# Reordering edges whose receivers are not sorted: who fills the ordered attribute table, and kernel inputs fed in shuffled order

A Trainium2 kernel in raw Bass, reviewed for correctness before it was run.

## The reference

~~~python
import numpy as np
import jax
import jax.numpy as jnp
def _softmax(x, axis=-1):
    return jax.nn.softmax(x, axis=axis)
def _gelu(x):
    return jax.nn.gelu(x, approximate=True)
def _silu(x):
    return jax.nn.silu(x)
def _sigmoid(x):
    return jax.nn.sigmoid(x)
def _layernorm(x, axis=-1, eps=1e-05):
    m = jnp.mean(x, axis=axis, keepdims=True)
    v = jnp.var(x, axis=axis, keepdims=True)
    return (x - m) / jnp.sqrt(v + eps)
def _scatter_add(tgt, idx, src, axis=0):
    return tgt.at[idx].add(src)
def _segment_sum(src, seg, n):
    return jax.ops.segment_sum(src, seg, n)
kernel_name = 'mk_gnn_resnorm_d2_gnn_r64_eb349b'
def setup_inputs(seed: int=0):
    np.random.seed(seed)
    _w = jnp.asarray
    def _rec_inputs():
        import jax
        import jax.numpy as jnp
        _gk = jax.random.key(seed)
        x = -0.0003713 + 1 * jax.random.normal(jax.random.fold_in(_gk, 1), (50000, 256), jnp.float32)
        src = jax.random.randint(jax.random.fold_in(_gk, 2), (12500,), 0, 50000, jnp.int32)
        dst = jnp.minimum((50000 * jax.random.uniform(jax.random.fold_in(_gk, 3), (12500,)) ** 2.0).astype(jnp.int32), 49999)
        _o = jnp.argsort(dst, stable=True)
        src = src[_o]
        dst = dst[_o]
        edge_attr_64 = -8.4373e-05 + 1.00001 * jax.random.normal(jax.random.fold_in(_gk, 12), (12500, 64), jnp.float32)
        edge_weight = jax.random.uniform(jax.random.fold_in(_gk, 14), (12500,), jnp.float32, 0.0, 0.999998)
        node_type_100 = jax.random.randint(jax.random.fold_in(_gk, 15), (50000,), 0, 100, jnp.int32)
        return (x, src, dst, edge_attr_64, edge_weight, node_type_100)
    x, src, dst, edge_attr_64, edge_weight, node_type_100 = _rec_inputs()
    def _L0_gnn_setup():
        import jax, jax.numpy as jnp
        import numpy as np
        N = 50000
        M = 12500
        H = 8
        DK = 32
        DV = 32
        DE = 256
        INV_SQRT_DK = float(1.0 / np.sqrt(DK))
        key = jax.random.key(seed)
        k0, k1, k2, k3 = jax.random.split(key, 4)
        x = jax.random.normal(k0, (N, DE), dtype=jnp.float32)
        edge_index = jax.random.randint(k1, (2, M), 0, N, dtype=jnp.int64)
        qkv_out = (2 * DK + DV) * H
        W_qkv = jax.random.normal(k2, (qkv_out, DE), dtype=jnp.float32) / np.sqrt(DE).astype(np.float32)
        b_qkv = jnp.zeros((qkv_out,), dtype=jnp.float32)
        W_ff = jax.random.normal(k3, (DE, DV * H), dtype=jnp.float32) / np.sqrt(DV * H).astype(np.float32)
        b_ff = jnp.zeros((DE,), dtype=jnp.float32)
        return {'x': x, 'edge_index': edge_index, 'W_qkv': W_qkv, 'b_qkv': b_qkv, 'W_ff': W_ff, 'b_ff': b_ff}
    _L0_gnn_all = _L0_gnn_setup()
    _L0_gnn_in = {k: v for k, v in _L0_gnn_all.items() if k in ('W_qkv', 'b_qkv', 'W_ff', 'b_ff')}
    del _L0_gnn_all
    def _L1_gnn_setup():
        import jax, jax.numpy as jnp
        import numpy as np
        N = 50000
        E = 12500
        C = 256
        RBF = 64
        NUM_SPECIES = 100
        CUTOFF = 5.0
        key = jax.random.key(seed)
        ks = jax.random.split(key, 10)
        node_z = jax.random.randint(ks[0], (N,), 0, NUM_SPECIES)
        node_feats = jax.random.normal(ks[1], (N, C), dtype=jnp.float32)
        senders = jax.random.randint(ks[2], (E,), 0, N)
        receivers = jnp.sort(jax.random.randint(ks[3], (E,), 0, N))
        edge_weight = jax.random.uniform(ks[4], (E,), dtype=jnp.float32)
        edge_feats = jax.random.normal(ks[5], (E, RBF), dtype=jnp.float32)
        embed_table = jax.random.normal(ks[6], (NUM_SPECIES, C), dtype=jnp.float32)
        lim_dp = float(np.sqrt(6.0 / (RBF + C)))
        W_dist = jax.random.uniform(ks[7], (RBF, C), minval=-lim_dp, maxval=lim_dp, dtype=jnp.float32)
        b_dist = jnp.zeros((C,), dtype=jnp.float32)
        lim_cb = float(np.sqrt(6.0 / (2 * C + C)))
        W_comb = jax.random.uniform(ks[8], (2 * C, C), minval=-lim_cb, maxval=lim_cb, dtype=jnp.float32)
        b_comb = jnp.zeros((C,), dtype=jnp.float32)
        return {'node_z': node_z, 'node_feats': node_feats, 'senders': senders, 'receivers': receivers, 'edge_weight': edge_weight, 'edge_feats': edge_feats, 'embed_table': embed_table, 'W_dist': W_dist, 'b_dist': b_dist, 'W_comb': W_comb, 'b_comb': b_comb}
    _L1_gnn_all = _L1_gnn_setup()
    _L1_gnn_in = {k: v for k, v in _L1_gnn_all.items() if k in ('embed_table', 'W_dist', 'b_dist', 'W_comb', 'b_comb')}
    del _L1_gnn_all
    return {'x': x, 'src': src, 'dst': dst, 'edge_attr_64': edge_attr_64, 'edge_weight': edge_weight, 'node_type_100': node_type_100, 'L0_gnn_W_qkv': _L0_gnn_in['W_qkv'], 'L0_gnn_b_qkv': _L0_gnn_in['b_qkv'], 'L0_gnn_W_ff': _L0_gnn_in['W_ff'], 'L0_gnn_b_ff': _L0_gnn_in['b_ff'], 'L1_gnn_embed_table': _L1_gnn_in['embed_table'], 'L1_gnn_W_dist': _L1_gnn_in['W_dist'], 'L1_gnn_b_dist': _L1_gnn_in['b_dist'], 'L1_gnn_W_comb': _L1_gnn_in['W_comb'], 'L1_gnn_b_comb': _L1_gnn_in['b_comb']}
def reference(x, src, dst, edge_attr_64, edge_weight, node_type_100, L0_gnn_W_qkv, L0_gnn_b_qkv, L0_gnn_W_ff, L0_gnn_b_ff, L1_gnn_embed_table, L1_gnn_W_dist, L1_gnn_b_dist, L1_gnn_W_comb, L1_gnn_b_comb):
    import jax
    import jax.numpy as jnp
    def _L0_gnn_ref(x, edge_index, W_qkv, b_qkv, W_ff, b_ff):
        import jax, jax.numpy as jnp
        import numpy as np
        N = 50000
        M = 12500
        H = 8
        DK = 32
        DV = 32
        DE = 256
        INV_SQRT_DK = float(1.0 / np.sqrt(DK))
        senders, receivers = (edge_index[0], edge_index[1])
        qkv = x @ W_qkv.T + b_qkv
        Q = qkv[:, :DK * H].reshape(N, H, DK)
        K = qkv[:, DK * H:2 * DK * H].reshape(N, H, DK)
        V = qkv[:, 2 * DK * H:].reshape(N, H, DV)
        att = jnp.einsum('mhd,mhd->mh', Q[receivers], K[senders]) * INV_SQRT_DK
        seg_max = jax.ops.segment_max(att, receivers, num_segments=N)
        e = jnp.exp(att - jax.lax.stop_gradient(seg_max)[receivers])
        denom = jax.ops.segment_sum(e, receivers, num_segments=N)[receivers]
        attention = jnp.where(denom > 0, e / denom, jnp.zeros_like(e))
        out = jax.ops.segment_sum(attention[:, :, None] * V[senders], receivers, num_segments=N)
        return out.reshape(N, H * DV) @ W_ff.T + b_ff
    def _L1_gnn_ref(node_z, node_feats, senders, receivers, edge_weight, edge_feats, embed_table, W_dist, b_dist, W_comb, b_comb):
        import jax, jax.numpy as jnp
        import numpy as np
        N = 50000
        E = 12500
        C = 256
        RBF = 64
        NUM_SPECIES = 100
        CUTOFF = 5.0
        cut = 0.5 * (jnp.cos(edge_weight * jnp.pi / CUTOFF) + 1.0)
        cut = cut * (edge_weight < CUTOFF).astype(jnp.float32)
        W = (edge_feats @ W_dist + b_dist) * cut[:, None]
        x_j = embed_table[node_z][senders]
        msgs = x_j * W
        agg = jax.ops.segment_sum(msgs, receivers, num_segments=node_feats.shape[0])
        out = jnp.concatenate([node_feats, agg], axis=1) @ W_comb + b_comb
        return out
    edge_index = jnp.stack([src, dst])
    x = _layernorm(x + _L0_gnn_ref(x, edge_index, L0_gnn_W_qkv, L0_gnn_b_qkv, L0_gnn_W_ff, L0_gnn_b_ff), axis=-1)
    x = _layernorm(x + _L1_gnn_ref(node_type_100, x, src, dst, edge_weight, edge_attr_64, L1_gnn_embed_table, L1_gnn_W_dist, L1_gnn_b_dist, L1_gnn_W_comb, L1_gnn_b_comb), axis=-1)
    return x
_drawn_inputs = setup_inputs
def setup_inputs(seed=0):
    import zlib
    import numpy as np
    out = dict(_drawn_inputs(seed))
    spreads = {'L0_gnn_b_qkv': (0.0, 0.296),
     'L0_gnn_b_ff': (0.0, 0.1),
     'L1_gnn_b_dist': (0.0, 0.324),
     'L1_gnn_b_comb': (0.0, 0.1)}
    factors = {'edge_weight': 8.0}
    for name, (base, spread) in spreads.items():
        noise = np.random.default_rng([zlib.crc32(name.encode()), seed]).standard_normal(out[name].shape)
        drawn = base * np.exp(spread * noise) if base else spread * noise
        out[name] = jnp.asarray(drawn.astype(out[name].dtype))
    for name, factor in factors.items():
        out[name] = (out[name] * factor).astype(out[name].dtype)
    return out
~~~

## The kernel before

This version passed the check below.

Parts that the change does not touch are left out, as marked.

~~~python
from contextlib import ExitStack
import concourse.bass as bass
from concourse import mybir
import numpy as np
P = 128
ALU = mybir.AluOpType
ACT = mybir.ActivationFunctionType
AX = mybir.AxisListType
F32 = mybir.dt.float32
BF16 = mybir.dt.bfloat16
I32 = mybir.dt.int32
F32R = mybir.dt.float32r
EPS = 1e-5
FAR = 1.0e30
SKIP = float(1 << 20)
CUTOFF = 5.0
def after(eng, sem, count):
    if not (isinstance(count, int) and count < 1):
        eng.wait_ge(sem, count)
def back(h, par, k, unroll=2):
    return h + (par - k) // unroll, (par - k) % unroll
def build(nc, x, src, dst, attr, weight, ntype, w_qkv, b_qkv, w_ff, b_ff, table, w_dist, b_dist, w_comb, b_comb, out):
    N, D = x.shape
    E, RBF = attr.shape
    SPECIES = table.shape[0]
    DC = D // P
    HD = 32
    HPC = P // HD
    SCALE = float(1.0 / np.sqrt(HD))
    ROWS = 4
    STEP = P * ROWS
    SLOTS = 4
    G = -(-N // STEP)
    REST = N - (G - 1) * STEP
    REST_J = 3
    REST_P = REST // REST_J
    assert REST_P * REST_J == REST and REST_P % 16 == 0 and REST_P <= P and G % 2 == 0
    EB = 2 * P
    B = -(-E // EB)
    T = 2 * B
    FULL_T, REST_E = divmod(E, P)
    CHUNKS = 10
    CHUNK = E // CHUNKS
# ... lines 44 to 46 left out
    def sb(name, shape, dt=F32):
        return ctx.enter_context(nc.sbuf_tensor(name, shape, dt))
    def sem(name):
        return ctx.enter_context(nc.semaphore(name))
    def sems(name):
        return [sem(f"{name}{i}") for i in range(2)]
    ps = ctx.enter_context(nc.psum_tensor("ps", [P, 8, 512], F32))
# ... lines 54 to 61 left out
    one_col = sb("one_col", [P, 1])
    unsorted = sb("unsorted", [1, 1], I32)
    half_pi = sb("half_pi", [P, 1])
    neg_half = sb("neg_half", [P, ROWS])
# ... lines 66 to 92 left out
    w_hi, w_lo = (late.enter_context(nc.sbuf_tensor(n, [P, DC, 3 * D], F32R)) for n in ("w_hi", "w_lo"))
    xs_lo, xd_hi = (late.enter_context(nc.sbuf_tensor(n, [P, 2, EB], F32R)) for n in ("xs_lo", "xd_hi"))
# ... lines 95 to 103 left out
    pairs_i, pairs_gt, descents = (early.enter_context(nc.sbuf_tensor(*a)) for a in (
        ("pairs_i", [T, 2, P], I32), ("pairs_gt", [T, P], F32), ("descents", [T, 1], F32)))
    dst_chunk, place, less, tied, early_tied = (early.enter_context(nc.sbuf_tensor(n, [P, CHUNK], dt)) for n, dt in (
        ("dst_chunk", I32), ("place", F32), ("less", F32), ("tied", F32), ("early_tied", F32)))
    s_dst, s_src, edge_i, rank_i = (early.enter_context(nc.sbuf_tensor(n, [P, T], I32)) for n in ("s_dst", "s_src", "edge_i", "rank_i"))
    s_wgt, dst_f, edge_f, rank = (early.enter_context(nc.sbuf_tensor(n, [P, T], F32)) for n in ("s_wgt", "dst_f", "edge_f", "rank"))
    part = early.enter_context(nc.sbuf_tensor("part", [P, 1], F32))
    m_rank, m_src, m_dst = (early.enter_context(nc.sbuf_tensor(n, [P, 1], I32)) for n in ("m_rank", "m_src", "m_dst"))
    m_wgt = early.enter_context(nc.sbuf_tensor("m_wgt", [P, 1], F32))
    m_attr = early.enter_context(nc.sbuf_tensor("m_attr", [P, RBF], F32))
    early.close()
    yn = sb("yn", [P, SLOTS, ROWS * D])
    junk = sb("junk", [P, ROWS, D])
    ss = sb("ss", [P, SLOTS, ROWS])
    sd2 = sb("sd2", [P, SLOTS, ROWS])
    r2 = sb("r2", [P, SLOTS, ROWS])
    on = sb("on", [P, SLOTS, ROWS * D])
    idx_b = sb("idx_b", [P, 3, 6], I32)
    cut_b = sb("cut_b", [P, 2, 2])
    xs = sb("xs", [P, 2, 2, D])
    xd = sb("xd", [P, 2, 2, D])
    at = sb("at", [P, 2, 2, RBF])
    atc = sb("atc", [P, 2, RBF + 1])
    dwin = sb("dwin", [P, 2, EB + 1], I32)
    tybc = sb("tybc", [P, 2, EB])
    same = sb("same", [P, 2, EB])
    neg = sb("neg", [P, 2, EB])
    hot = sb("hot", [P, EB], BF16)
    xs_hi = sb("xs_hi", [P, 2, EB], F32R)
    xd_lo = sb("xd_lo", [P, 2, EB], F32R)
    xdT = sb("xdT", [P, 2, 2, EB])
    qT = sb("qT", [P, 2, EB])
    vT = sb("vT", [P, 2, EB])
    prod = sb("prod", [P, 2, EB])
    atT = sb("atT", [RBF + 1, EB])
    emb = sb("emb", [P, 2, EB])
    msg = sb("msg", [P, 2, EB])
    mx = sb("mx", [P, 2, 2, EB + 1])
    dlt = sb("dlt", [P, 2, EB])
    raw = sb("raw", [P, 2, EB])
    ub = sb("ub", [P, 2, EB])
    resc = sb("resc", [P, 2, EB])
    ex = sb("ex", [P, 2, EB])
    ev = sb("ev", [P, 2, EB])
    den = sb("den", [P, 2, 2, EB])
    num = sb("num", [P, 2, 2, EB])
    agg = sb("agg", [P, 2, 2, EB])
    rd = sb("rd", [P, 2, 2, HPC])
    rdx = sb("rdx", [P, 2, 2, P])
    oT = sb("oT", [P, 2, EB])
    zeT = sb("zeT", [P, 2, EB])
    est = sb("est", [P, 2, 6])
    mom = sb("mom", [P, 4, 2])
    er_a = sb("er_a", [P, 4])
    er = sb("er", [P, 4])
    t2 = sb("t2", [P, 2, D])
    ye = sb("ye", [P, 2, 2, D])
    oe = sb("oe", [P, 2, 2, D])
    s_w = sem("weights_landed")
    s_rows = sem("edge_rows_landed")
    s_pad = sem("pads_set")
    s_const = sem("constants_set")
    s_lane = sem("lane_ready")
    s_id = sem("ident_ready")
    s_wchain = sem("weight_arithmetic")
    s_cm = sem("column_mean_ready")
    s_wready = sem("mix_weights_ready")
    s_wtp = sem("weight_transposed")
    s_wtc = sem("weight_copied")
    s_ef = sem("edge_rows_float")
    s_ep = sem("edge_columns_transposed")
    s_ec = sem("edge_columns_copied")
    s_sin = sem("cosine_ready")
    s_echain = sem("edge_arithmetic")
    s_idx = sem("edge_indices_ready")
    s_hs = sem("constants_cleared")
    s_wsum = sem("weight_sums")
    s_tab = sem("table_parts")
    s_pool_passed = sem("pool_waits_passed")
    s_dve_passed = sem("vector_waits_passed")
    s_sp_passed = sem("sync_waits_passed")
    o_rows = sem("receiver_pairs_landed")
    o_gt = sem("receiver_pairs_compared")
    o_desc = sem("descents_counted")
    o_sum = sem("descents_summed")
    o_flag = sem("order_known")
    o_copied = sem("edges_copied")
    o_attr = sem("attributes_copied_over")
    o_done = sem("edges_in_order")
    q_iota = sem("sort_counters_ready")
    q_cols = sem("sort_columns_landed")
    q_base = sem("sort_columns_ready")
    q_chunk = sem("sort_chunk_landed")
    q_used = sem("sort_chunk_used")
    q_step = sem("sort_comparisons")
    q_part = sem("sort_partial_counts")
    q_shift = sem("sort_edge_numbers_shifted")
    q_rank = sem("ranks_ready")
    q_col = sem("moved_columns_ready")
    q_attr = sem("moved_attributes_landed")
    q_out = sem("moved_rows_landed")
    n_x = [sem(f"node_rows_landed{i}") for i in range(SLOTS)]
    n_out = [sem(f"node_rows_stored{i}") for i in range(SLOTS)]
    n_ty = [sem(f"type_landed{i}") for i in range(SLOTS)]
    n_ti = sem("type_index_copied")
    n_tf = sem("type_float")
    n_z = sem("node_z_ready")
    n_tp = sem("node_z_transposed")
    n_tc = sem("node_zT_copied")
    n_y = sem("node_product_ready")
    n_st = sem("node_stats")
    n_mv = sem("node_moments")
    n_s1 = sem("node_std1")
    n_r1 = sem("node_rstd1")
    n_yy = sem("node_y_ready")
    n_ss = sem("node_squares_summed")
    n_s2 = sem("node_std2")
    n_r2 = sem("node_rstd2")
    n_oa = sem("node_output_scalar_half")
    n_od = sem("node_output_vector_half")
    e_at = sems("attributes_landed")
    e_g = sems("gathers_landed")
    e_sc = sems("scatter_landed")
    s_w1 = sem("node_weights_landed")
    e_sci = sem("scatter_indices_copied")
    e_idx = sem("block_indices_copied")
    e_fc = sem("block_columns_copied")
    e_atc = sem("attributes_scaled")
    e_dw = sems("receivers_landed")
    e_tb = sems("types_landed")
    s_tyt = sem("types_transposed")
    s_tyc = sem("types_copied")
    s_tys = sem("types_stored")
    e_hot = sem("onehot_ready")
    e_same = sem("same_receiver_ready")
    e_neg = sem("restart_offset_ready")
    e_xsp = sem("source_rows_transposed")
    e_xdp = sem("receiver_rows_transposed")
    e_xsc = sem("source_rows_copied")
    e_xdc = sem("receiver_rows_copied")
    e_xdh = sem("receiver_high_parts")
    e_xdl = sem("receiver_low_parts")
    e_xsl = sem("source_low_parts")
    s_wlo = sem("weight_low_parts")
    e_qp = sem("q_product")
    e_kp = sem("k_product")
    e_vp = sem("v_product")
    e_q = sem("q_ready")
    e_v = sem("v_ready")
    e_prod = sem("qk_ready")
    e_attp = sem("scores_ready")
    e_atp = sem("attributes_transposed")
    e_atT = sem("attributes_copied")
    e_embp = sem("embedding_product")
    e_emb = sem("embedding_copied")
    e_wdp = sem("filter_product")
    e_msg = sem("messages_ready")
    e_m0 = sem("maximum_carried")
    e_m = sem("running_maximum_ready")
    e_d = sem("score_minus_maximum")
    e_raw = sem("rescale_exponential")
    e_u = sem("maximum_drop")
    e_resc = sem("rescale_ready")
    e_ex = sem("exponential_ready")
    e_ev = sem("weighted_values_ready")
    e_den = sem("denominator_ready")
    e_num = sem("numerator_ready")
    e_agg = sem("aggregate_ready")
    e_denp = sem("denominator_columns")
# ... lines 273 to 281 left out
    e_ra = sem("edge_var_eps")
    e_r = sem("edge_rstds")
    e_aggp = sem("aggregate_product")
    e_t2 = sem("aggregate_term_ready")
    e_mixp = sem("mix_product")
    e_y = sem("edge_y_ready")
    e_ss = sem("edge_squares_summed")
    e_oe = sem("edge_output_ready")
    src_o = nc.dram_tensor("src_o", [E], I32).ap()
    dst_o = nc.dram_tensor("dst_o", [E], I32).ap()
    weight_o = nc.dram_tensor("weight_o", [E], F32).ap()
    attr_o = nc.dram_tensor("attr_o", [E, RBF], F32).ap()
    type_rows = nc.dram_tensor("type_rows", [T * P], F32).ap()
    block = ctx.enter_context(nc.Block())
    x_steps = x[0:(G - 1) * STEP, :].rearrange("(g p j) d -> g p (j d)", p=P, j=ROWS)
    o_steps = out[0:(G - 1) * STEP, :].rearrange("(g p j) d -> g p (j d)", p=P, j=ROWS)
    x_rest = x[(G - 1) * STEP:N, :].rearrange("(p j) d -> p (j d)", j=REST_J)
    o_rest = out[(G - 1) * STEP:N, :].rearrange("(p j) d -> p (j d)", j=REST_J)
    attr_blocks = attr_o[0:(B - 1) * EB, :].rearrange("(b t p) r -> b p t r", t=2, p=P)
    ntype_rows = ntype.rearrange("(n a) -> n a", a=1)
    def inside(g):
        return not isinstance(g, int) or 0 <= g < G
    def size(g):
        return (REST_P, REST_J) if isinstance(g, int) and g == G - 1 else (P, ROWS)
    def node_steps(eng, node, first=0):
        for g in range(first, 2 * SLOTS):
            node(*divmod(g, SLOTS))
        H = (G - 3) // SLOTS
        with eng.Fori(2, H) as h:
            for q in range(SLOTS):
                node(h, q)
        for g in range(SLOTS * H, G):
            node(*divmod(g, SLOTS))
    def within(b):
        return not isinstance(b, int) or 0 <= b < B
    def upto(b):
        return min(b, B) if isinstance(b, int) else b
    def edge_turns(eng, edge):
        for b in range(4):
            edge(*divmod(b, 2))
        with eng.Fori(2, B // 2) as h:
            for par in range(2):
                edge(h, par)
        for b in range(B // 2 * 2, B + 3):
            edge(*divmod(b, 2))
    def own(eng, passed):
        eng.sem_inc(passed, 1)
    @block.sync
    def _(sp):
        with nc.allow_non_contiguous_dma(reason="bias columns, once"):
            sp.dma_start(wc[:], w_comb.rearrange("(c p) n -> p c n", p=P)).then_inc(s_w1, 16)
            sp.dma_start(bc[:], b_comb.rearrange("(a n) -> a n", a=1).to_broadcast([P, D])).then_inc(s_w1, 16)
            sp.dma_start(bff_row[:], b_ff.rearrange("(a n) -> a n", a=1).to_broadcast([P, D])).then_inc(s_w1, 16)
            sp.dma_start(bff_col[:], b_ff.rearrange("(c p) -> p c", p=P)).then_inc(s_w1, 16)
            sp.wait_ge(s_pad, 1)
            for k, a in enumerate((dst, dst[1:E])):
                n = a.shape[0]
                full = n // P
                sp.dma_start(pairs_i[0:full, k, :], a[0:full * P].rearrange("(t p) -> t p", p=P)).then_inc(o_rows, 16)
                sp.dma_start(pairs_i[full:full + 1, k, 0:n - full * P],
                             a[full * P:n].rearrange("(t p) -> t p", t=1)).then_inc(o_rows, 16)
            for g in range(SLOTS):
                sp.dma_start(xin[:, g, :], x_steps[g]).then_inc(n_x[g], 16)
            for to, a in ((src_o, src), (dst_o, dst), (weight_o, weight)):
                sp.dma_start(to.rearrange("(a n) -> a n", n=CHUNK // 2), a.rearrange("(a n) -> a n", n=CHUNK // 2)).then_inc(o_copied, 16)
            sp.wait_ge(o_done, 1)
            for k, a in enumerate((src_o, dst_o, dst_o[1:E])):
                n = a.shape[0]
                full = n // P
                sp.dma_start(rows_i[0:full, k, :], a[0:full * P].rearrange("(t p) -> t p", p=P)).then_inc(s_rows, 16)
                sp.dma_start(rows_i[full:full + 1, k, 0:n - full * P],
                             a[full * P:n].rearrange("(t p) -> t p", t=1)).then_inc(s_rows, 16)
            sp.dma_start(rows_f[0:FULL_T, 3, :], weight_o[0:FULL_T * P].rearrange("(t p) -> t p", p=P)).then_inc(s_rows, 16)
            sp.dma_start(rows_f[FULL_T:FULL_T + 1, 3, 0:REST_E],
                         weight_o[FULL_T * P:E].rearrange("(t p) -> t p", t=1)).then_inc(s_rows, 16)
            sp.dma_start(w_raw[:, 0:3 * DC, :], w_qkv.rearrange("(c p) n -> p c n", p=P)).then_inc(s_w, 16)
            sp.dma_start(w_raw[:, 3 * DC:, :], w_ff.rearrange("(c p) n -> p c n", p=P)).then_inc(s_w, 16)
            sp.dma_start(bqkv[:], b_qkv.rearrange("(c p) -> p c", p=P)).then_inc(s_w, 16)
            sp.dma_start(wd[0:RBF, :], w_dist).then_inc(s_w, 16)
            sp.dma_start(wd[RBF:RBF + 1, :], b_dist.rearrange("(a n) -> a n", a=1)).then_inc(s_w, 16)
            sp.dma_start(tab[:], table).then_inc(s_w, 16)
            sp.dma_start(attr_o, attr).then_inc(o_attr, 16)
        def load(h, q):
            g = SLOTS * h + q
            sp.wait_ge(n_z, g - SLOTS + 1)
            own(sp, s_sp_passed)
            sp.wait_ge(n_tp, 2 * (g - SLOTS + 1))
            if size(g) == (P, ROWS):
                sp.dma_start(xin[:, q, :], x_steps[g]).then_inc(n_x[q], 16)
            else:
                sp.dma_start(xin[0:REST_P, q, 0:REST_J * D], x_rest).then_inc(n_x[q], 16)
        def store(h, q):
            g = SLOTS * h + q
            sp.wait_ge(n_od, g + 1)
            sp.wait_ge(n_oa, g + 1)
            if size(g) == (P, ROWS):
                sp.dma_start(o_steps[g], on[:, q, :]).then_inc(n_out[q], 16)
            else:
                sp.dma_start(o_rest, on[0:REST_P, q, 0:REST_J * D]).then_inc(n_out[q], 16)
        def node(h, q):
            load(h, q)
            hs, qs = back(h, q, LAG, SLOTS)
            if inside(SLOTS * hs + qs):
                store(hs, qs)
        LAG = 6
        node_steps(sp, node, first=SLOTS)
        for g in range(G - LAG, G):
            store(*divmod(g, SLOTS))
        def row(a, lo, hi):
            return a[lo:hi].rearrange("(a n) -> a n", a=1)
        def edge_loads(h, par):
            b = 2 * h + par
            e0 = EB * b
            after(sp, e_same, b - 1)
            last = isinstance(b, int) and b == B - 1
            n = E - e0 if last else EB
            if isinstance(b, int):
                if b == 0:
                    sp.dma_start(dwin[:, 0, 1:EB + 1], row(dst_o, 0, EB).to_broadcast([P, EB])).then_inc(e_dw[0], 16)
                else:
                    sp.dma_start(dwin[:, par, 0:n + 1], row(dst_o, e0 - 1, e0 + n).to_broadcast([P, n + 1])).then_inc(e_dw[par], 16)
            else:
                sp.dma_start(dwin[:, par, :], dst_o[bass.ds(e0 - 1, EB + 1)].rearrange("(a n) -> a n", a=1).to_broadcast([P, EB + 1])).then_inc(e_dw[par], 16)
            after(sp, e_hot, b - 1)
            own(sp, s_sp_passed)
            sp.dma_start(tybc[:, par, :], type_blocks[b:b + 1, :].to_broadcast([P, EB]) if isinstance(b, int)
                         else type_blocks[bass.ds(b, 1), :].to_broadcast([P, EB])).then_inc(e_tb[par], 16)
            after(sp, e_atc, 3 * (b - 1))
            own(sp, s_sp_passed)
            if last:
                sp.dma_start(at[:, par, 0, :], attr_o[e0:e0 + P, :]).then_inc(e_at[par], 16)
                sp.dma_start(at[0:REST_E, par, 1, :], attr_o[e0 + P:E, :]).then_inc(e_at[par], 16)
            else:
                sp.dma_start(at[:, par, :, :], attr_blocks[b]).then_inc(e_at[par], 16)
        type_blocks = type_rows.rearrange("(b n) -> b n", n=EB)
        sp.wait_ge(s_tyc, 1)
        sp.dma_start(type_rows.rearrange("(t p) -> t p", p=P), ty_rows[:]).then_inc(s_tys, 16)
        sp.wait_ge(s_tys, 16)
        sp.wait_ge(o_attr, 16)
        for b in range(4):
            edge_loads(*divmod(b, 2))
        with sp.Fori(2, B // 2) as h:
            for par in range(2):
                edge_loads(h, par)
        edge_loads(B // 2, 0)
        for q in range(SLOTS):
            sp.wait_ge(n_out[q], 16 * len(range(q, G, SLOTS)))
    @block.gpsimd
    def _(pool):
        pool.memset(rows_i[:], -1).then_inc(s_const, 1)
        pool.memset(rows_f[:, 3, :], 0.0).then_inc(s_const, 1)
        pool.memset(pairs_i[:], -1).then_inc(s_const, 1)
        pool.wait_ge(s_const, 3)
        pool.memset(ident[:], 0.0).then_inc(s_pad, 1)
        pool.memset(neg_half[:], -0.5).then_inc(s_const, 1)
        pool.memset(ones_mean[:], 1.0 / D).then_inc(s_const, 1)
        pool.wait_ge(s_pad, 1)
        pool.affine_select(out=ident[:], in_=ident[:], compare_op=ALU.not_equal, fill=1.0, base=0,
                           pattern=[[-1, P]], channel_multiplier=1).then_inc(s_id, 1)
        pool.wait_ge(s_const, 5)
        def move(t, e0):
            own(pool, s_pool_passed)
            for to, a in ((m_rank, rank_i), (m_src, s_src), (m_dst, s_dst), (m_wgt, s_wgt)):
                pool.tensor_copy(to[:], a[:, t:t + 1] if isinstance(t, int) else a[:, bass.ds(t, 1)]).then_inc(q_col, 1)
            pool.dma_start(m_attr[:], attr[e0:e0 + P, :] if isinstance(t, int) else attr[bass.ds(e0, P), :]).then_inc(q_attr, 16)
            pool.wait_ge(q_col, 4 * (t + 1))
            own(pool, s_pool_passed)
            pool.wait_ge(q_attr, 16 * (t + 1))
            own(pool, s_pool_passed)
            for to, a in ((src_o.rearrange("(n a) -> n a", a=1), m_src), (dst_o.rearrange("(n a) -> n a", a=1), m_dst),
                          (weight_o.rearrange("(n a) -> n a", a=1), m_wgt), (attr_o, m_attr)):
                pool.indirect_dma_start(to, bass.IndirectOffsetOnAxis(m_rank[:], 0), a[:], None,
                                        bounds_check=E - 1, oob_is_err=False).then_inc(q_out, 16)
            pool.wait_ge(q_out, 64 * (t + 1))
        pool.wait_ge(o_flag, 1)
        with pool.If(pool.value_load(unsorted[0:1, 0:1], min_val=0, max_val=E) > 1):
            pool.iota(dst_chunk[:], [[1, CHUNK]], base=0, channel_multiplier=0).then_inc(q_iota, 1)
            pool.iota(edge_i[:, 0:T - 1], [[P, T - 1]], base=0, channel_multiplier=1).then_inc(q_iota, 1)
            pool.iota(edge_i[:, T - 1:T], [[0, 1]], base=E - P, channel_multiplier=1).then_inc(q_iota, 1)
            with nc.allow_non_contiguous_dma(reason="only where the receivers aren't in order"):
                for to, a in ((s_dst, dst), (s_src, src), (s_wgt, weight)):
                    pool.dma_start(to[:, 0:T - 1], a[0:(T - 1) * P].rearrange("(t p) -> p t", p=P)).then_inc(q_cols, 16)
                    pool.dma_start(to[:, T - 1:T], a[E - P:E].rearrange("(p a) -> p a", a=1)).then_inc(q_cols, 16)
            pool.wait_ge(q_base, 4)
            pool.dma_start(dst_chunk[:], dst[0:CHUNK].rearrange("(a n) -> a n", a=1).to_broadcast([P, CHUNK])).then_inc(q_chunk, 16)
            with pool.Fori(1, CHUNKS) as c:
                pool.wait_ge(q_used, c)
                own(pool, s_pool_passed)
                pool.dma_start(dst_chunk[:], dst[bass.ds(c * CHUNK, CHUNK)].rearrange("(a n) -> a n", a=1).to_broadcast([P, CHUNK])).then_inc(q_chunk, 16)
            pool.wait_ge(q_rank, 1)
            pool.wait_ge(o_copied, 16 * 3)
            pool.wait_ge(o_attr, 16)
            with pool.Fori(0, T - 1) as t:
                move(t, t * P)
            move(T - 1, E - P)
        pool.wait_ge(o_copied, 16 * 3)
        pool.sem_inc(o_done, 1)
        def z_add(h, q):
            g = SLOTS * h + q
            np_, nj = size(g)
            pool.wait_ge(n_x[q], 16 * (h + 1))
            after(pool, n_st, g - 1)
            z = zin[0:np_, q % 2, 0:nj * D].rearrange("p (j d) -> p j d", j=nj)
            xx = xin[0:np_, q, 0:nj * D].rearrange("p (j d) -> p j d", j=nj)
            bb = bff_row[0:np_, :].rearrange("p (a d) -> p a d", a=1).to_broadcast([np_, nj, D])
            pool.tensor_tensor(z, xx, bb, ALU.add).then_inc(n_z, 1)
        def type_gather(h, q):
            g = SLOTS * h + q
            after(pool, n_ty[q], 16 * h)
            own(pool, s_pool_passed)
            pool.tensor_copy(ty_idx[:, q, :], src_i[:, g:g + 1] if isinstance(g, int) else src_i[:, bass.ds(g, 1)]).then_inc(n_ti, 1)
            pool.wait_ge(n_ti, g + 1)
            after(pool, n_tf, g - SLOTS + 1)
            own(pool, s_pool_passed)
            pool.indirect_dma_start(ty[:, q, :], None, ntype_rows, bass.IndirectOffsetOnAxis(ty_idx[:, q, :], 0)).then_inc(n_ty[q], 16)
        def type_float(h, q):
            g = SLOTS * h + q
            pool.wait_ge(n_ty[q], 16 * (h + 1))
            own(pool, s_pool_passed)
            pool.tensor_copy(tyf[:, g:g + 1] if isinstance(g, int) else tyf[:, bass.ds(g, 1)], ty[:, q, :]).then_inc(n_tf, 1)
        def node(h, q):
            z_add(h, q)
            type_float(*back(h, q, 2, SLOTS))
            type_gather(h, q)
        pool.iota(lane_i[:], [[0, 1]], base=0, channel_multiplier=1).then_inc(s_lane, 1)
        pool.wait_ge(s_w1, 16 * 4)
        z_add(0, 0)
        z_add(0, 1)
        pool.wait_ge(s_idx, 1)
        type_gather(0, 0)
        type_gather(0, 1)
        node_steps(pool, node, first=2)
        for g in range(G - 2, G):
            type_float(g // SLOTS, g % SLOTS)
        pool.wait_ge(n_tf, G)
        def indices(h, par):
            b = 2 * h + par
            after(pool, e_g[par], 64 * h)
            after(pool, e_atc, 3 * (b - 1))
            own(pool, s_pool_passed)
            pool.tensor_copy(idx_b[:, par, :], idx[:, b, :]).then_inc(e_idx, 1)
            pool.tensor_copy(cut_b[:, par, :], cut[:, b, :]).then_inc(e_fc, 1)
        def gathers(h, par):
            b = 2 * h + par
            pool.wait_ge(e_idx, b + 1)
            after(pool, e_xsp, b - 1)
            after(pool, e_xdp, b - 1)
            own(pool, s_pool_passed)
            for t in range(2):
                pool.indirect_dma_start(xs[:, par, t, :], None, x, bass.IndirectOffsetOnAxis(idx_b[:, par, t:t + 1], 0)).then_inc(e_g[par], 16)
                pool.indirect_dma_start(xd[:, par, t, :], None, x, bass.IndirectOffsetOnAxis(idx_b[:, par, 2 + t:3 + t], 0)).then_inc(e_g[par], 16)
        def drop(h, par):
            b = 2 * h + par
            pool.wait_ge(e_m, 2 * (b + 1))
            pool.wait_ge(e_m0, b + 1)
            after(pool, e_raw, b)
            pool.tensor_tensor(ub[:], mx[:, par, :, 0:EB], mx[:, par, :, 1:EB + 1], ALU.subtract).then_inc(e_u, 1)
        def weigh(h, par):
            b = 2 * h + par
            pool.wait_ge(e_ex, b + 1)
            pool.wait_ge(e_v, 2 * (b + 1))
            after(pool, e_num, 2 * b)
            pool.tensor_tensor(ev[:], ex[:], vT[:], ALU.mult).then_inc(e_ev, 1)
        def rstds(b):
            after(pool, e_mv, 2 * upto(b - 1))
            after(pool, e_ss, 2 * upto(b - 2))
            after(pool, e_y, 2 * upto(b - 2))
            after(pool, e_oe, 2 * upto(b - 3))
            own(pool, s_pool_passed)
            pool.tensor_scalar(er_a[:], mom[:, :, 1], 1.0, EPS, ALU.mult, ALU.add).then_inc(e_ra, 1)
            pool.wait_ge(e_ra, b - 1)
            pool.tensor_tensor(er[:], er_a[:], neg_half[:], ALU.pow).then_inc(e_r, 1)
        def scatter_indices(h, par):
            b = 2 * h + par
            own(pool, s_pool_passed)
            pool.tensor_copy(idx_b[:, 2, 2 * par:2 * par + 2], idx[:, b, 4:6]).then_inc(e_sci, 1)
        def scatter(h, par):
# ... lines 559 to 587 left out
        L = B // 2
# ... lines 589 to 591 left out
    def _(pe):
# ... lines 593 to 636 left out
        last.then_inc(s_ep, 1)
        pe.wait_ge(o_flag, 1)
        pe.wait_ge(s_ec, 1)
        node_steps(pe, node)
# ... lines 641 to 877 left out
    def _(dve):
# ... lines 879 to 910 left out
        dve.wait_ge(o_sum, 1)
        dve.tensor_copy(unsorted[:], ps[0:1, 3, 0:1]).then_inc(o_flag, 1)
        dve.wait_ge(o_flag, 1)
        def compare(c, t):
            n = 5 * (c * T + t)
# ... lines 916 to 931 left out
            own(dve, s_dve_passed)
        with dve.If(dve.value_load(unsorted[0:1, 0:1], min_val=0, max_val=E) > 1):
            dve.wait_ge(q_iota, 3)
            dve.wait_ge(q_cols, 16 * 6)
# ... lines 936 to 939 left out
            dve.wait_ge(q_base, 4)
            with dve.Fori(0, CHUNKS) as c:
                dve.wait_ge(q_chunk, 16 * (c + 1))
                own(dve, s_dve_passed)
                with dve.Fori(0, T) as t:
                    compare(c, t)
                dve.tensor_scalar(edge_f[:], edge_f[:], -float(CHUNK), None, ALU.add).then_inc(q_shift, 1)
                dve.wait_ge(q_shift, c + 1)
                own(dve, s_dve_passed)
                dve.sem_inc(q_used, 1)
            dve.tensor_copy(rank_i[:], rank[:]).then_inc(q_rank, 1)
        dve.wait_ge(s_rows, 16 * 8)
# ... lines 952 to 1106 left out
                    dve.tensor_tensor_scan(out=agg[:, p1, c, :], data0=same[:, p1, :], data1=msg[:, c, :],
                                           initial=agg[:, 1 - p1, c, EB - 1:EB], op0=ALU.mult, op1=ALU.add).then_inc(e_agg, 1)
            if now:
                dve.wait_ge(e_tb[par], 16 * (h + 1))
                after(dve, e_embp, b)
                dve.tensor_scalar(hot[0:SPECIES, :], tybc[0:SPECIES, par, :], lane[0:SPECIES, 0:1], None, ALU.is_equal).then_inc(e_hot, 1)
                dve.wait_ge(e_dw[par], 16 * (h + 1))
                dve.tensor_tensor(same[:, par, :], dwin[:, par, 1:EB + 1], dwin[:, par, 0:EB], ALU.is_equal).then_inc(e_same, 1)
                dve.wait_ge(e_same, b + 1)
                dve.tensor_scalar(neg[:, par, :], same[:, par, :], -1.0, FAR, ALU.add, ALU.mult).then_inc(e_neg, 1)
                dve.wait_ge(e_kp, b + 1)
                after(dve, e_attp, b)
                for c in range(2):
                    dve.wait_ge(e_q, 2 * b + c + 1)
                    dve.scalar_tensor_tensor(out=prod[:, c, :], in0=bank(4)[:, c, :], scalar=bqkv[:, 2 + c:3 + c], in1=qT[:, c, :],
                                             op0=ALU.add, op1=ALU.mult).then_inc(e_prod, 1)
            if one:
                dve.wait_ge(e_rdp, upto(b))
                dve.wait_ge(e_num, 2 * upto(b))
                after(dve, e_ffp, upto(b - 1))
                dve.tensor_tensor(oT[:], bank(7), num[:, p1], ALU.mult).then_inc(e_o, 1)
            if now:
                after(dve, e_m, 2 * b)
                after(dve, e_u, b - 1)
                dve.tensor_copy(mx[:, par, :, 0:1], mx[:, 1 - par, :, EB:EB + 1]).then_inc(e_m0, 1)
                dve.wait_ge(e_m0, b + 1)
                dve.wait_ge(e_neg, b + 1)
                dve.wait_ge(e_attp, b + 1)
                for c in range(2):
                    dve.tensor_tensor_scan(out=mx[:, par, c, 1:EB + 1], data0=neg[:, par, :], data1=bank(6)[:, c, :],
                                           initial=mx[:, par, c, 0:1], op0=ALU.add, op1=ALU.max).then_inc(e_m, 1)
                dve.wait_ge(e_m, 2 * (b + 1))
                after(dve, e_ex, b)
                dve.tensor_tensor(dlt[:], bank(6), mx[:, par, :, 1:EB + 1], ALU.subtract).then_inc(e_d, 1)
            if one:
                dve.wait_ge(e_ffp, upto(b))
                after(dve, e_mixp, upto(b - 1))
                for c in range(2):
                    dve.scalar_tensor_tensor(out=zeT[:, c, :], in0=bank(1)[:, c, :], scalar=bff_col[:, c:c + 1], in1=xdT[:, p1, c, :],
                                             op0=ALU.add, op1=ALU.add).then_inc(e_z, 1)
            if now:
                dve.wait_ge(e_raw, b + 1)
                after(dve, e_num, 2 * b)
                dve.scalar_tensor_tensor(out=resc[:], in0=raw[:], scalar=1.0,
                                         in1=same[:, par, :].rearrange("p (a n) -> p a n", a=1).to_broadcast([P, 2, EB]),
                                         op0=ALU.min, op1=ALU.mult).then_inc(e_resc, 1)
                dve.wait_ge(e_resc, b + 1)
                dve.wait_ge(e_ex, b + 1)
                after(dve, e_denp, b - 1)
                after(dve, e_den, 2 * b)
                for c in range(2):
                    dve.tensor_tensor_scan(out=den[:, par, c, :], data0=resc[:, c, :], data1=ex[:, c, :],
                                           initial=den[:, 1 - par, c, EB - 1:EB], op0=ALU.mult, op1=ALU.add).then_inc(e_den, 1)
        dve.wait_ge(n_tp, 2 * G)
        dve.wait_ge(n_z, G)
        for k in range(DC):
            dve.wait_ge(s_wtc, 3 * (k + 1))
            dve.tensor_tensor(w_lo[:, k, 0:2 * D], ps[:, 4 + 2 * k, :], w_hi[:, k, 0:2 * D], ALU.subtract).then_inc(s_wlo, 1)
            dve.tensor_tensor(w_lo[:, k, 2 * D:3 * D], ps[:, 5 + 2 * k, 0:D], w_hi[:, k, 2 * D:3 * D], ALU.subtract).then_inc(s_wlo, 1)
        dve.wait_ge(s_w, 16 * 6)
        dve.tensor_copy(tab3[:, 0, :], tab[:]).then_inc(s_tab, 1)
        dve.wait_ge(s_tab, 1)
        dve.tensor_tensor(tab_res[:], tab[:], tab3[:, 0, :], ALU.subtract).then_inc(s_tab, 1)
        dve.wait_ge(s_tab, 2)
        dve.tensor_copy(tab3[:, 1, :], tab_res[:]).then_inc(s_tab, 1)
        dve.wait_ge(s_tab, 3)
        dve.tensor_tensor(tab[:], tab_res[:], tab3[:, 1, :], ALU.subtract).then_inc(s_tab, 1)
        dve.wait_ge(s_tab, 4)
        dve.tensor_copy(tab3[:, 2, :], tab[:]).then_inc(s_tab, 1)
        dve.wait_ge(s_tab, 5)
        edge_turns(dve, edge)
    ctx.close()
_INS = ["x", "src", "dst", "edge_attr_64", "edge_weight", "node_type_100", "L0_gnn_W_qkv", "L0_gnn_b_qkv", "L0_gnn_W_ff",
        "L0_gnn_b_ff", "L1_gnn_embed_table", "L1_gnn_W_dist", "L1_gnn_b_dist", "L1_gnn_W_comb", "L1_gnn_b_comb"]
def kernel(**inputs):
    import numpy as _np
    import concourse.bacc as _bacc
    from concourse import mybir as _mybir
    from concourse.bass_utils import run_bass_kernel_spmd as _run
    nc = _bacc.Bacc("TRN2", target_bir_lowering=False, num_devices=1)
    arrays, args = {}, []
    for name in _INS:
        a = _np.ascontiguousarray(inputs[name])
        arrays[f"in_{name}_dram"] = a
        args.append(nc.dram_tensor(f"in_{name}_dram", a.shape, _mybir.dt.from_np(a.dtype), kind="ExternalInput").ap())
    out = nc.dram_tensor("out_dram", inputs["x"].shape, _mybir.dt.float32, kind="ExternalOutput").ap()
    build(nc, *args, out)
    r = _run(nc, [arrays], core_ids=[0])
    return r.results[0]["out_dram"]
~~~

## The change

The kernel keeps edge copies ordered by receiver in DRAM and sorts on chip only when the receivers are out of order. The change stops copying all attributes into `attr_o` up front. The sync engine reads the order flag and copies `attr` only when the edges are already in order; otherwise the gpsimd engine's scatter fills `attr_o` and signals `o_attr` itself. The host wrapper also shuffles the four edge arrays with one common permutation, so that the on-chip sort runs and the result can still be compared with the reference.

~~~diff
--- before.py
+++ after.py
@@ -187,9 +187,9 @@
     o_desc = sem("descents_counted")
     o_sum = sem("descents_summed")
     o_flag = sem("order_known")
     o_copied = sem("edges_copied")
-    o_attr = sem("attributes_copied_over")
+    o_attr = sem("attributes_in_order")
     o_done = sem("edges_in_order")
     q_iota = sem("sort_counters_ready")
     q_cols = sem("sort_columns_landed")
     q_base = sem("sort_columns_ready")
@@ -359,9 +359,11 @@
             sp.dma_start(bqkv[:], b_qkv.rearrange("(c p) -> p c", p=P)).then_inc(s_w, 16)
             sp.dma_start(wd[0:RBF, :], w_dist).then_inc(s_w, 16)
             sp.dma_start(wd[RBF:RBF + 1, :], b_dist.rearrange("(a n) -> a n", a=1)).then_inc(s_w, 16)
             sp.dma_start(tab[:], table).then_inc(s_w, 16)
-            sp.dma_start(attr_o, attr).then_inc(o_attr, 16)
+            sp.wait_ge(o_flag, 1)
+            with sp.If(sp.value_load(unsorted[0:1, 0:1], min_val=0, max_val=E) < 2):
+                sp.dma_start(attr_o, attr).then_inc(o_attr, 16)
         def load(h, q):
             g = SLOTS * h + q
             sp.wait_ge(n_z, g - SLOTS + 1)
             own(sp, s_sp_passed)
@@ -469,12 +471,12 @@
                 own(pool, s_pool_passed)
                 pool.dma_start(dst_chunk[:], dst[bass.ds(c * CHUNK, CHUNK)].rearrange("(a n) -> a n", a=1).to_broadcast([P, CHUNK])).then_inc(q_chunk, 16)
             pool.wait_ge(q_rank, 1)
             pool.wait_ge(o_copied, 16 * 3)
-            pool.wait_ge(o_attr, 16)
             with pool.Fori(0, T - 1) as t:
                 move(t, t * P)
             move(T - 1, E - P)
+            pool.sem_inc(o_attr, 16)
         pool.wait_ge(o_copied, 16 * 3)
         pool.sem_inc(o_done, 1)
         def z_add(h, q):
             g = SLOTS * h + q
@@ -1184,10 +1186,13 @@
     from concourse import mybir as _mybir
     from concourse.bass_utils import run_bass_kernel_spmd as _run
     nc = _bacc.Bacc("TRN2", target_bir_lowering=False, num_devices=1)
     arrays, args = {}, []
+    perm = _np.random.RandomState(1).permutation(12500)
     for name in _INS:
         a = _np.ascontiguousarray(inputs[name])
+        if name in ("src", "dst", "edge_attr_64", "edge_weight"):
+            a = _np.ascontiguousarray(a[perm])
         arrays[f"in_{name}_dram"] = a
         args.append(nc.dram_tensor(f"in_{name}_dram", a.shape, _mybir.dt.from_np(a.dtype), kind="ExternalInput").ap())
     out = nc.dram_tensor("out_dram", inputs["x"].shape, _mybir.dt.float32, kind="ExternalOutput").ap()
     build(nc, *args, out)
~~~

## The check

The check is the build for the chip, then a run in the instruction-level simulator with its race detector on. The run must end, and the outputs must be finite and agree with the reference within bounds. The ways it can end:

A. it passes
B. a data race: two accesses to the same memory (SBUF, PSUM or DRAM) that nothing orders, a PSUM bank conflict among them
C. a semaphore race: a wait that different increments can meet, or an increment or clear that is not ordered with a wait and can change what the wait sees
D. deadlock or hang: instructions wait on each other for ever, whether the build finds the cycle, the simulator stops, or the run times out
E. NaN or inf turns up in an output or on the way
F. wrong values: finite, but they differ from the reference by more than the check allows
G. a read of memory that was never written or still holds another tile's data, or an access out of bounds
H. the build refuses the kernel: no space, an operand or instruction that the hardware rules do not allow, or a check of the builder such as low-precision accumulation
I. the chip stops the program with an error

## The review, before the run

**What now runs.** The shuffled `dst` has about 6250 descents. Adding the one from the last receiver against the `-1` pad, `unsorted` is far above 1. Sorted input gives exactly 1, so `> 1` on gpsimd and vector and `< 2` on sync are complements. The unsorted branch runs on gpsimd and vector, and sync skips its copy.

**Deadlock.** In the old text sync waited `sp.wait_ge(o_done, 1)` before issuing the attribute copy, while gpsimd's unsorted branch waited `o_attr` before raising `o_done`. That is a cycle on unsorted input, and the new text removes that wait.
- The chain is now `o_flag`, sort, `q_rank`, moves, `o_attr`, `o_done`, then sync's row loads.
- `o_copied` and the first `xin` loads are issued before sync blocks.
- Vector and gpsimd enter their branches directly after `o_flag`.
- PE starts node steps after `s_ec`, which needs rows loaded after `o_done`.
- Inside the sort, chunk 0 needs `q_base` 4 and chunk c needs `q_used` ≥ c. Vector raises `q_used` once per chunk, and its `q_chunk` wait of `16 * (c + 1)` matches one DMA per chunk.

**`o_attr`.** Exactly one source executes: sync's DMA or `pool.sem_inc(o_attr, 16)`. The only remaining wait is sync's `sp.wait_ge(o_attr, 16)`, so no other increment can satisfy it.

**`attr_o`.** The writers are 98 scatters. Each `move` ends with `pool.wait_ge(q_out, 64 * (t + 1))`, covering all four DMAs. The last wait, 6272, precedes the `sem_inc`, and sync waits before `edge_loads`. The DMA notes in the Trainium skill (DMA: Bandwidth & Descriptors) say only the full count shows that data landed; every wait here is a full count. With the bulk copy skipped there is no write-after-write against it.

**Coverage of `attr_o`.** E = 12500 and T = 98. Columns 0–96 hold edges 0–12415, and column 97 holds 12372–12499. The 44 repeated edges have the same rank and data, and moves 96 and 97 are ordered by `q_out`. Ranks with a tie-break on edge number form a permutation, so every row is written and each scatter has unique indices.

**`src_o`, `dst_o`, `weight_o`.** Sync's copies finish before the scatters through `pool.wait_ge(o_copied, 16 * 3)`. Sync reads them back after `o_done`.

**Staging tiles.** `m_*` are refilled only after `q_out`. The scatters wait on `q_col` 4(t+1) and `q_attr` 16(t+1). `s_src` and `s_wgt` reach gpsimd through vector's `q_cols` wait and then `q_base`.

**Memory shared with `early`.** The sort buffers take about 30 KB per partition, against about 36 KB for `yn`, `junk`, the statistics and `on`. Those are node-phase tiles, and PE's node steps follow `o_done` transitively. Vector and gpsimd finish the sort earlier in their own streams. Scalar's opening lines are not shown.

**Flag read.** `sp.wait_ge(o_flag, 1)` precedes the load. `unsorted` is written once and lives outside `early`. The `value_load` and `If` pattern already builds on two engines, and sync already uses register loops.

**Host shuffle.** One `perm` indexes `src`, `dst`, weights and attributes, while node arrays stay untouched. The reference is invariant to edge order. Only rounding within equal-receiver segments changes.

**Numerics.** Receivers below 50000 and edge numbers below 12500 are exact in float32. `edge_f` shifts by 1250 per chunk, consistent with `place` counting from 0.

**Least trust.** The sort body, especially `compare`, whose lines are partly absent. The previous version's passing run never executed it on sorted input. It carries 980 inner trips, nested register counts up to 4900 and dynamic columns. A missing wait there would be reported as a race, and a long simulation could time out. The visible waits are careful and complete.

Chances: A 0.70, B 0.08, C 0.04, D 0.07, E 0.01, F 0.04, G 0.02, H 0.03, I 0.01.

Forecast: A

## The result

The version passed the check.

## An earlier try

An earlier version of this change deadlocked:

~~~text
DeadlockException: Deadlock detected!
simulate(): machine quiescent with 38 timeline(s) still parked — deadlock:
  core 0 I-1313: parked on DeviceAcquire { device: Engine { engine: PE, component: WAIT_STAGE }, role: OTHER, parts: DeviceParts { mask: 65535, mode: 0 } }
  core 0 I-1313: parked on SemWait { wait: SyncWait { sync_type: semaphore, id: 111, ant_name: Some("edge_rows_float"), wait_mode: sem_ge_imm, wait_value: Some(1), wait_reg: None }, receive_overhead_ns: 29 }
  core 0 I-1314: parked on DeviceAcquire { device: Engine { engine: PE, component: WAIT_STAGE }, role: OTHER, parts: DeviceParts { mask: 65535, mode: 0 } }
  core 0 I-1315: parked on DeviceAcquire { device: Engine { engine: PE, component: WAIT_STAGE }, role: OTHER, parts: DeviceParts { mask: 65535, mode: 0 } }
  core 0 I-1316: parked on DeviceAcquire { device: Engine { engine: PE, component: WAIT_STAGE }, role: OTHER, parts: DeviceParts { mask: 65535, mode: 0 } }
  core 0 I-1319: parked on DeviceAcquire { device: Engine { engine: PE, component: WAIT_STAGE }, role: OTHER, parts: DeviceParts { mask: 65535, mode: 0 } }
[cut]
~~~

From that version to this one:

~~~diff
--- before.py
+++ after.py
@@ -182,19 +182,19 @@
     s_pool_passed = sem("pool_waits_passed")
     s_dve_passed = sem("vector_waits_passed")
     s_sp_passed = sem("sync_waits_passed")
     o_rows = sem("receiver_pairs_landed")
     o_gt = sem("receiver_pairs_compared")
     o_desc = sem("descents_counted")
     o_sum = sem("descents_summed")
     o_flag = sem("order_known")
     o_copied = sem("edges_copied")
-    o_attr = sem("attributes_copied_over")
+    o_attr = sem("attributes_in_order")
     o_done = sem("edges_in_order")
     q_iota = sem("sort_counters_ready")
     q_cols = sem("sort_columns_landed")
     q_base = sem("sort_columns_ready")
     q_chunk = sem("sort_chunk_landed")
     q_used = sem("sort_chunk_used")
     q_step = sem("sort_comparisons")
     q_part = sem("sort_partial_counts")
     q_shift = sem("sort_edge_numbers_shifted")
@@ -354,19 +354,21 @@
             sp.dma_start(rows_f[0:FULL_T, 3, :], weight_o[0:FULL_T * P].rearrange("(t p) -> t p", p=P)).then_inc(s_rows, 16)
             sp.dma_start(rows_f[FULL_T:FULL_T + 1, 3, 0:REST_E],
                          weight_o[FULL_T * P:E].rearrange("(t p) -> t p", t=1)).then_inc(s_rows, 16)
             sp.dma_start(w_raw[:, 0:3 * DC, :], w_qkv.rearrange("(c p) n -> p c n", p=P)).then_inc(s_w, 16)
             sp.dma_start(w_raw[:, 3 * DC:, :], w_ff.rearrange("(c p) n -> p c n", p=P)).then_inc(s_w, 16)
             sp.dma_start(bqkv[:], b_qkv.rearrange("(c p) -> p c", p=P)).then_inc(s_w, 16)
             sp.dma_start(wd[0:RBF, :], w_dist).then_inc(s_w, 16)
             sp.dma_start(wd[RBF:RBF + 1, :], b_dist.rearrange("(a n) -> a n", a=1)).then_inc(s_w, 16)
             sp.dma_start(tab[:], table).then_inc(s_w, 16)
-            sp.dma_start(attr_o, attr).then_inc(o_attr, 16)
+            sp.wait_ge(o_flag, 1)
+            with sp.If(sp.value_load(unsorted[0:1, 0:1], min_val=0, max_val=E) < 2):
+                sp.dma_start(attr_o, attr).then_inc(o_attr, 16)
         def load(h, q):
             g = SLOTS * h + q
             sp.wait_ge(n_z, g - SLOTS + 1)
             own(sp, s_sp_passed)
             sp.wait_ge(n_tp, 2 * (g - SLOTS + 1))
             if size(g) == (P, ROWS):
                 sp.dma_start(xin[:, q, :], x_steps[g]).then_inc(n_x[q], 16)
             else:
                 sp.dma_start(xin[0:REST_P, q, 0:REST_J * D], x_rest).then_inc(n_x[q], 16)
@@ -464,22 +466,22 @@
                     pool.dma_start(to[:, T - 1:T], a[E - P:E].rearrange("(p a) -> p a", a=1)).then_inc(q_cols, 16)
             pool.wait_ge(q_base, 4)
             pool.dma_start(dst_chunk[:], dst[0:CHUNK].rearrange("(a n) -> a n", a=1).to_broadcast([P, CHUNK])).then_inc(q_chunk, 16)
             with pool.Fori(1, CHUNKS) as c:
                 pool.wait_ge(q_used, c)
                 own(pool, s_pool_passed)
                 pool.dma_start(dst_chunk[:], dst[bass.ds(c * CHUNK, CHUNK)].rearrange("(a n) -> a n", a=1).to_broadcast([P, CHUNK])).then_inc(q_chunk, 16)
             pool.wait_ge(q_rank, 1)
             pool.wait_ge(o_copied, 16 * 3)
-            pool.wait_ge(o_attr, 16)
             with pool.Fori(0, T - 1) as t:
                 move(t, t * P)
             move(T - 1, E - P)
+            pool.sem_inc(o_attr, 16)
         pool.wait_ge(o_copied, 16 * 3)
         pool.sem_inc(o_done, 1)
         def z_add(h, q):
             g = SLOTS * h + q
             np_, nj = size(g)
             pool.wait_ge(n_x[q], 16 * (h + 1))
             after(pool, n_st, g - 1)
             z = zin[0:np_, q % 2, 0:nj * D].rearrange("p (j d) -> p j d", j=nj)
             xx = xin[0:np_, q, 0:nj * D].rearrange("p (j d) -> p j d", j=nj)
~~~

## Which parts matter

Each of these was run through the same check:

- the change without its part at lines 191 to 191 (from `o_attr = sem("attributes_copied_over")`) of the kernel before: passed the check
- the change without its part at lines 363 to 363 (from `sp.dma_start(attr_o, attr).then_inc(o_attr, 16)`) of the kernel before: gave wrong values ("output 0 (50000, 256): relative error 1.248e-01 (under 2e-2 is asked for); farthest at (381, 160): 2.3236565589904785 for -1.0097647905349731")
- the change without its part at lines 473 to 473 (from `pool.wait_ge(o_attr, 16)`) of the kernel before: deadlocked ("DeadlockException: Deadlock detected! / simulate(): machine quiescent with 38 timeline(s) still parked — deadlock: /   core 0 I-1328: parked on DeviceAcquire { device: Engine { engine: PE, component: WAIT_STAGE }, role: OTHER, parts: DeviceParts { mask: 65535, mode: 0 } }")

## Why

**The cycle that had to go.** In code order, sync reaches `sp.wait_ge(o_done, 1)` first and `sp.dma_start(attr_o, attr).then_inc(o_attr, 16)` only later, after the row and weight loads. Gpsimd, on unsorted input, reached `pool.wait_ge(o_attr, 16)` first and `pool.sem_inc(o_done, 1)` only later. Sync held the increment that gpsimd wanted, behind a wait for gpsimd. On sorted input gpsimd skips the branch, so the previous version could pass.

The earlier try had the host shuffle and the old device order, and it deadlocked. Its log shows an instruction parked in PE's wait stage on "edge_rows_float" reaching 1. This is downstream: the edge rows are loaded by sync only after `o_done`. The producer of that semaphore stands in lines left out.

**Two of the device edits were tested one by one, and both are needed.**
- With `pool.wait_ge(o_attr, 16)` kept, the run deadlocked. Gpsimd stops before its own `pool.sem_inc(o_attr, 16)` and before `o_done`. Sync is stopped at `o_done`, and would skip its copy on this input anyway.
- With the sync line left unconditional, the run ended but gave wrong values, relative error 1.248e-01. Gpsimd's scatters fill `attr_o` in receiver order, `o_done` rises, and sync then copies raw `attr` over them. Edges then take other edges' attributes, while `src_o`, `dst_o` and `weight_o` stay sorted.

In that variant gpsimd's 16 alone could also satisfy sync's `sp.wait_ge(o_attr, 16)`. The run reported wrong values, not a race, so this second weakness is not shown as a failure.

**Why the new order holds.** `sp.wait_ge(o_flag, 1)` precedes the flag load. `< 2` on sync and `> 1` on gpsimd are complements over integers, so exactly one side raises `o_attr` by 16. `pool.sem_inc(o_attr, 16)` does not track a DMA by itself. It is safe because each `move` ends with `pool.wait_ge(q_out, 64 * (t + 1))`. The last such wait asks for 64 * 98 = 6272, which is every scatter's full count. Sync's remaining `sp.wait_ge(o_attr, 16)` stands before the edge loads. Dropping the `q_out` wait would let `o_attr` rise with scatters still in flight (not run).

**Coverage.** Columns 0 to 96 hold edges 0 to 12415, and column 97 starts at 12372, so all 12500 edges are moved. The 44 repeats carry the same data to the same ranks. The passing run was on shuffled edges, so the sort itself produced usable ranks, including its lines left out above.

**What does not matter.** The version without the rename of `o_attr` passed.

**Not settled.** `kernel` now always shuffles with one fixed permutation, so the run took only the unsorted branch. Sync's conditional copy was never taken in this run. The sorted path of the new code is not run.

## On a chip

The simulator pass leaves open the scattered 4-byte writes into `src_o`, `dst_o` and `weight_o`, where neighbouring ranks share a small stretch of DRAM. The Trainium skill's page on DMA bandwidth and descriptors says that transfers under 512 B make the DMA engine read, modify and write, but does not say whether neighbouring small plain writes disturb each other. No chip run is shown.

## The review in hindsight

The forecast was right. The deciding step was placing both waits in code order: sync waited for `o_done` "before issuing the attribute copy, while gpsimd's unsorted branch waited `o_attr` before raising `o_done`". The earlier try's deadlock agrees with that cycle. The run with the gpsimd wait kept also deadlocked, but there sync would skip its copy, and gpsimd waits for an increment that it raises itself only later. The remark "With the bulk copy skipped there is no write-after-write against it" names what the run with the unconditional copy broke, which gave wrong values. Closing `o_attr` by counting which source executes also held.

The review leaves one thing unsaid. It notes that the two comparisons are complements and that sync skips its copy on this input, but not that the host shuffle therefore keeps sync's conditional copy from being exercised by this check. The place it trusted least, the sort body, caused no failure.

## What to carry to other kernels

When a branch is run for the first time by changing the inputs, place every wait in that branch and its signaller in code order on both engines: the old order passed on sorted edges and deadlocked on shuffled ones. Removing one wait from such a cycle may not be enough by itself. If the signaller also writes the same buffer, it may now write after the ordered result is in place, as the wrong values from the unconditional copy show. Where two exclusive branches raise one semaphore, check that exactly one of them runs, and that a plain increment stands behind a wait for the full count of the DMAs it vouches for.
